# A change to a kernel

A Trainium2 kernel in raw Bass. Each change is traced through the code before it is run; then its result is given, and at the end why.

## The inputs

From the reference program:

~~~python
kernel_name = 'mk_flamingo_gated_d4_seqx_r8_c6f1cf'
~~~

The reference program's inputs, by name, type and shape:

~~~text
x: float32 [4, 256, 128]
ctx_1024: float32 [4, 256, 128]
mask_BxSxS2_bk0: bool [4, 256, 256]
g_xattn: float32 [4]
g_ffn: float32 [4]
L0_xattn_Wq: float32 [128, 128]
L0_xattn_Wk: float32 [128, 128]
L0_xattn_Wv: float32 [128, 128]
L0_xattn_Wo: float32 [128, 128]
L0_ffn_W_Q: float32 [128, 128]
L0_ffn_W_K: float32 [128, 128]
L0_ffn_W_O: float32 [128, 128]
L0_ffn_W_inv: float32 [128, 128]
L0_ffn_V_fwd: float32 [8, 128, 64]
L0_ffn_W_fwd: float32 [8, 128, 64]
L0_ffn_U_fwd: float32 [8, 128, 64]
L0_ffn_b_fwd: float32 [8, 128]
L0_ffn_V_inv: float32 [8, 128, 64]
L0_ffn_W_inv_exp: float32 [8, 128, 64]
L0_ffn_U_inv: float32 [8, 128, 64]
L0_ffn_b_inv: float32 [8, 128]
L0_ffn_router_w1: float32 [128, 128]
L0_ffn_router_b1: float32 [128]
L0_ffn_router_w2: float32 [8, 128]
L0_ffn_router_b2: float32 [8]
L0_ffn_alpha_bi: float32 []
L0_ffn_expert_bias: float32 [8]
L1_xattn_Wq: float32 [1024, 128]
L1_xattn_Wkv: float32 [2048, 128]
L1_xattn_Wo: float32 [128, 1024]
L1_xattn_nbias: float32 [1]
L1_ffn_centroids: float32 [8, 128]
L1_ffn_gamma: float32 [8, 128]
L1_ffn_beta: float32 [8, 128]
L1_ffn_W1: float32 [8, 512, 128]
L1_ffn_b1: float32 [8, 512]
L1_ffn_W2: float32 [8, 128, 512]
L1_ffn_b2: float32 [8, 128]
L2_ffn_kernel: float32 [128, 128]
L2_ffn_bias: float32 [128]
L2_ffn_a: float32 [128, 16]
L2_ffn_b: float32 [16, 128]
L3_xattn_ln_l_w: float32 [128]
L3_xattn_ln_l_b: float32 [128]
L3_xattn_ln_c_w: float32 [128]
L3_xattn_ln_c_b: float32 [128]
L3_xattn_Wq: float32 [128, 1024]
L3_xattn_Wkv: float32 [128, 2048]
L3_xattn_Wo: float32 [1024, 128]
L3_xattn_bo: float32 [128]
L3_ffn_gate_w: float32 [8, 128]
L3_ffn_gate_k: float32 [8, 128, 512]
L3_ffn_up_k: float32 [8, 128, 512]
L3_ffn_down_k: float32 [8, 512, 128]
L3_ffn_sh_gate: float32 [128, 256]
L3_ffn_sh_up: float32 [128, 256]
L3_ffn_sh_down: float32 [256, 128]
~~~

## The kernel

This version passes the check below. Parts that the changes do not touch are left out, as marked.

~~~python
from contextlib import ExitStack
import numpy as np
import concourse.bass as bass
from concourse import mybir
F32 = mybir.dt.float32
F32R = mybir.dt.float32r
U8 = mybir.dt.uint8
ALU = mybir.AluOpType
ACT = mybir.ActivationFunctionType
AX = mybir.AxisListType
P = 128
B, S, D = 4, 256, 128
T = B * S
NT = T // P
H = 16
HALF = 512
E = 8
BLK = 32
GH = P // BLK
NG = H // GH
DH8 = D // H
DH = 64
NQ = 4
QW = 4 * DH
NKT = 4
# ... lines 26 to 48 left out
W_SH = 768
NF = 4
class Order:
    def __init__(self, eng, sem):
        self.eng, self.sem = eng, sem
        self.base, self.i, self.per, self.local = 0, None, 0, 0
    def loop(self, i, per):
        self.i, self.per, self.local = i, per, 0
    def end(self, passes):
        assert self.local == self.per, (self.local, self.per)
        self.base += passes * self.per
        self.i, self.per, self.local = None, 0, 0
    def done(self, ins):
        ins.then_inc(self.sem, 1)
        if self.i is None:
            self.base += 1
        else:
            self.local += 1
        return ins
    def wait(self):
        self.eng.wait_ge(self.sem, self.base if self.i is None else self.i * self.per + (self.base + self.local))
    def step(self, ins):
        self.done(ins)
        self.wait()
class Signal:
# ... lines 74 to 80 stand in the diff
        def sb(name, shape, dt=F32):
            return stack.enter_context(nc.sbuf_tensor(name, shape, dt))
        def sem(name):
            return stack.enter_context(nc.semaphore(name))
        sm = sb("small_operands", [P, N_SMALL])
        res = sb("residual", [P, NT, D])
        xn = sb("normed_tokens", [P, NT, D])
        xf = sb("normed_t", [P, T])
        xh = sb("normed_t_high", [P, T], F32R)
        xl = sb("normed_t_low", [P, T], F32R)
        out_t = sb("sublayer_out_t", [P, T])
        ctok = sb("context_tokens", [P, NT, D])
        ch = sb("context_t_high", [P, T], F32R)
        cl = sb("context_t_low", [P, T], F32R)
        gate = sb("tanh_gates", [P, 8])
        mask_u8 = sb("mask_bytes", [P, 2 * T], U8)
# ... lines 97 to 103 left out
        rt = sb("ln_newton", [P, NT])
# ... lines 105 to 117 left out
        ps = stack.enter_context(nc.psum_tensor("banks", [P, 8, HALF], F32))
        def bank(i, n=1):
            return ps[:, i, :] if n == 1 else ps[:, i:i + n, :].rearrange("p a b -> p (a b)")
# ... lines 121 to 145 left out
        def signals(prefix, passes, **per):
            return {k: Signal(sem(f"{prefix}_{k}"), n, passes) for k, n in per.items()}
        def splits(m):
            return m - (m > 6)
        def norm_dve_tokens(dve, order, n, src, dst, meanwhile=None):
# ... lines 151 to 163 left out
            order.step(nc.vector.tensor_tensor(rt[:, :], rs[:, :], rs[:, :], ALU.mult))
            order.step(nc.vector.tensor_tensor(rt[:, :], rt[:, :], ve[:, :], ALU.mult))
            order.step(nc.vector.tensor_scalar(rt[:, :], rt[:, :], -0.5, 1.5, ALU.mult, ALU.add))
            order.step(nc.vector.tensor_tensor(rs[:, :], rs[:, :], rt[:, :], ALU.mult))
# ... lines 168 to 173 left out
        def norm_pe(pe, n, m, src=xn):
            for h in range(2):
                for t in range(4 * h, 4 * h + 4):
                    pe.wait_ge(s_xn, NT * n + t + 1)
                    last = nc.tensor.transpose(ps[:, 6 + h, (t % 4) * P:(t % 4 + 1) * P], src[:, t, :], ident)
# ... lines 179 to 190 left out
        def norm_dve_split(dve, order, m, hi, lo, from_bank=True):
            for h in range(2):
                dve.wait_ge(s_xf, 2 * m + h + 1)
                src = bank(6 + h) if from_bank else half(xf, h)
                if not from_bank:
                    order.step(nc.vector.tensor_copy(half(hi, h), src))
                nc.vector.tensor_tensor(half(lo, h), src, half(hi, h).bitcast(F32), ALU.subtract).then_inc(s_xs, 1)
        def back_pe(pe):
            for h in range(2):
                for t in range(4):
                    last = nc.tensor.transpose(ps[:, 6 + h, t * P:(t + 1) * P],
                                               out_t[:, (4 * h + t) * P:(4 * h + t + 1) * P], ident)
                last.then_inc(s_rt, 1)
        def tokens_pe(src, w):
            for h in range(2):
                for t in range(4):
                    last = nc.tensor.matmul(ps[:, 6 + h, t * P:(t + 1) * P],
                                            src[:, (4 * h + t) * P:(4 * h + t + 1) * P], w, start=True, stop=True)
                last.then_inc(s_rt, 1)
        def back_dve(dve, order, r, n, signal=None):
            for h in range(2):
# ... lines 212 to 215 left out
                if signal is None:
                    order.done(ins)
                else:
                    ins.then_inc(signal, 1)
            if signal is None:
                order.wait()
        A = signals("a", NG, w=2, q=4, hi=4, y=4, km=8, v=2, mx=16, red=16, m2=2, mt=2, yf=2, s=8, p=8, pv=8,
                    raw=2, rt=2, att=2)
# ... lines 224 to 226 left out
        a_km = [wr[:, 3072 + 1024 * j:4096 + 1024 * j] for j in range(GH)]
# ... lines 228 to 238 left out
        def small_passes(eng, slot):
            with eng.Fori(0, NG - 2) as i:
# ... lines 241 to 246 left out
        def small_pe(pe, c, m):
            def at(i, name, k):
                pe.wait_ge(A[name].sem, A[name].at(c, i, k))
            def project(i, x, k):
# ... lines 251 to 255 left out
                mm3(bank(5), (a_wh[:, k * P:(k + 1) * P], a_wl[:, k * P:(k + 1) * P]), src).then_inc(A["q"].sem, 1)
            def maxima(i, x, n):
                t, j0 = 4 * (x % 2) + n // 2, 2 * (n % 2)
                if n == 0:
                    at(i, "km", 4 * x + 4)
                if n >= 2:
                    at(i, "red", 8 * x + n - 1)
                for j in range(j0, j0 + 2):
                    last = nc.tensor.matmul(ps[:, 6 + n % 2, (j % 2) * S:(j % 2 + 1) * S],
                                            a_y[:, t * P:(t + 1) * P], a_km[j][:, (t // 2) * S:(t // 2 + 1) * S],
                                            start=True, stop=True)
                last.then_inc(A["mx"].sem, 1)
            def maxima_back(i, x):
                at(i, "m2", x + 1)
                for t in range(4):
                    last = nc.tensor.transpose(ps[:, 6, t * P:(t + 1) * P],
                                               a_m2[:, 4 * (x % 2) + t, :, :].rearrange("p j c -> p (j c)"), ident)
                last.then_inc(A["mt"].sem, 1)
            def scores(x, u):
                b, kb = 2 * (x % 2) + u // 2, u % 2
                for j in range(GH):
                    last = nc.tensor.matmul(ps[:, 2 * (u % 2) + j // 2, (j % 2) * S:(j % 2 + 1) * S],
                                            a_km[j][:, b * S + kb * P:b * S + (kb + 1) * P],
                                            a_yf[:, b * S:(b + 1) * S], start=True, stop=True)
                last.then_inc(A["s"].sem, 1)
            def values(i, x, u):
                if u == 0:
                    at(i, "v", x + 1)
                at(i, "p", 4 * x + u + 1)
                for j in range(GH):
                    last = nc.tensor.matmul(ps[BLK * j:BLK * (j + 1), 4, (u // 2) * S:(u // 2 + 1) * S],
                                            a_vg[:, 4 * (x % 2) + u, j, :], a_p[u % 2][:, j * S:(j + 1) * S],
                                            start=u % 2 == 0, stop=u % 2 == 1)
                last.then_inc(A["pv"].sem, 1)
            def sums_back(i, x):
                at(i, "raw", x + 1)
                for t in range(4 * (x % 2), 4 * (x % 2) + 4):
                    last = nc.tensor.transpose(ps[:, 5, (t % 4) * P:(t % 4 + 1) * P],
                                               a_raw[:, t * P:(t + 1) * P], ident)
                last.then_inc(A["rt"].sem, 1)
            def slot(i, x, asking, projecting, maxing):
# ... lines 297 to 299 left out
                at(i, "yf", x + 1)
# ... lines 301 to 305 left out
                values(i, x, 0)
# ... lines 307 to 310 left out
                values(i, x, 1)
                more(5)
                scores(x, 3)
                values(i, x, 2)
                more(6)
                values(i, x, 3)
# ... lines 317 to 322 left out
                if asking:
                    at(i, "att", x + 1)
# ... lines 325 to 337 left out
        def small_act(act, c):
# ... lines 339 to 344 left out
            def at(i, name, k):
                act.wait_ge(A[name].sem, A[name].at(c, i, k))
            def high(i, x, k, used=True):
# ... lines 348 to 350 left out
                nc.scalar.activation(half(a_hi, k), bank(5), ACT.Copy).then_inc(A["hi"].sem, 1)
            def value_tiles(i, x):
                t = slice(4 * (x % 2), 4 * (x % 2) + 4)
                nc.scalar.activation(a_vg[:, t, :, 0:DH8],
                                     vsrc[:, t, bass.ds((i + x // 2) * BLK, BLK)].rearrange("p t (j d) -> p t j d", j=GH),
                                     ACT.Copy).then_inc(A["v"].sem, 1)
            def slot(i, x, asking, projecting, maxing):
                for u in range(4):
# ... lines 359 to 361 left out
                    if u >= 2:
                        at(i, "pv", 4 * x + u - 1)
                    nc.scalar.activation(a_p[u % 2], bank(2 * (u % 2), 2), ACT.Exp,
                                         scale=float(1.0 / np.sqrt(np.float32(DH8)))).then_inc(A["p"].sem, 1)
                at(i, "pv", 4 * x + 4)
                nc.scalar.activation(half(a_raw, x % 2), bank(4), ACT.Copy).then_inc(A["raw"].sem, 1)
# ... lines 368 to 384 left out
        def small_weights(dve, c, i, raw, r0, loaded=None):
            if loaded is not None:
                dve.wait_ge(loaded, 16)
            wqk = raw[:, bass.ds(i * W_A + r0, 2 * P)]
            nc.vector.tensor_copy(a_wh, wqk).then_inc(A["w"].sem, 1)
            dve.wait_ge(A["w"].sem, A["w"].at(c, i, 1))
            nc.vector.tensor_tensor(a_wl, wqk, a_wh.bitcast(F32), ALU.subtract).then_inc(A["w"].sem, 1)
        def small_dve(dve, order, c, raw, r0, before_last=None):
            def at(i, name, k):
                dve.wait_ge(A[name].sem, A[name].at(c, i, k))
            def stack(i, x, k):
                at(i, "hi", 2 * x + k + 1)
                nc.vector.scalar_tensor_tensor(out=half((a_y, a_ky)[k], x % 2), in0=half(a_hi, k).bitcast(F32),
                                               scalar=col(("lo_q", "lo_k")[k]), in1=bank(5),
                                               op0=ALU.mult, op1=ALU.add).then_inc(A["y"].sem, 1)
            def masked_keys(i, x, heads=range(GH)):
                at(i, "y", 2 * x + 2)
                for j in heads:
                    nc.vector.tensor_scalar(half(a_km[j], x % 2), half(a_ky, x % 2).bitcast(F32), col("one_rows"),
                                            col("head", j, 1), ALU.add, ALU.mult).then_inc(A["km"].sem, 1)
            def largest(i, x, n):
                t, j0 = 4 * (x % 2) + n // 2, 2 * (n % 2)
                at(i, "mx", 8 * x + n + 1)
                nc.vector.tensor_reduce(a_nm[:, t, j0:j0 + 2], bank(6 + n % 2).rearrange("p (j k) -> p j k", j=2),
                                        AX.X, ALU.max, negate=True).then_inc(A["red"].sem, 1)
            def minus(i, x):
                h = x % 2
                at(i, "red", 8 * x + 8)
                nm = a_nm[:, 4 * h:4 * h + 4, :]
                hi = a_m2[:, 4 * h:4 * h + 4, :, 24]
                lo = a_m2[:, 4 * h:4 * h + 4, :, 25]
                order.step(nc.vector.tensor_copy(hi.bitcast(F32R), nm))
                nc.vector.tensor_tensor(lo.bitcast(F32R), nm, hi, ALU.subtract).then_inc(A["m2"].sem, 1)
            def queries(i, x):
                at(i, "mt", x + 1)
                nc.vector.tensor_tensor(half(a_yf, x % 2), bank(6), half(a_y, x % 2).bitcast(F32), ALU.add)\
                    .then_inc(A["yf"].sem, 1)
            def normalise(i, x):
                at(i, "rt", x + 1)
                h = x % 2
                sums = bank(5).rearrange("p (t j c) -> p t j c", t=4, j=GH)
                rec = a_rec[:, 4 * h:4 * h + 4, :]
                order.step(nc.vector.reciprocal(rec, sums[:, :, :, DH8]))
                nc.vector.tensor_tensor(
                    a_att[:, 4 * h:4 * h + 4, bass.ds(i * BLK, BLK)].rearrange("p t (j d) -> p t j d", j=GH),
                    sums[:, :, :, 0:DH8], rec.unsqueeze(3).to_broadcast((P, 4, GH, DH8)), ALU.mult)\
                    .then_inc(A["att"].sem, 1)
            def slot(i, x, asking, projecting, maxing):
# ... lines 433 to 441 left out
                if asking and x == 1:
                    small_weights(dve, c, i + 2, raw, r0)
# ... lines 444 to 458 left out
            small_weights(dve, c, 1, raw, r0)
# ... lines 460 to 475 left out
        def small_out_pe(pe):
            pe.wait_ge(A["att"].sem, A["att"].at(0, NG, 0))
            for h in range(2):
                for t in range(4 * h, 4 * h + 4):
                    last = nc.tensor.transpose(ps[:, h, (t % 4) * P:(t % 4 + 1) * P], a_att[:, t, :], ident)
# ... lines 481 to 487 left out
        W = signals("w", NQ, w=2, qk=8, eh=12, el=12, vp=4, va=4, s=8, y=8, p=8, ps=8, pv=8, pvc=4, dn=4,
                    rec=4, rb=4, at=4, o=4, acc=4)
# ... lines 490 to 498 left out
        def wide_passes(eng, body):
            with eng.Fori(0, NQ - 1) as i:
                body(i, True)
            body(NQ - 1, False)
        def wide_pe(pe, c, m, raw, r0):
            def at(i, name, k):
                pe.wait_ge(W[name].sem, W[name].at(c, i, k))
            def project(i, k):
                p, h = k // 2 % 2, k % 2
                at(i, "w", 2 * (k // 4) + 2)
                for n in range(2):
                    w = [t[:, n * QW + p * P:n * QW + (p + 1) * P] for t in w_w]
                    src = (half(ch, h), half(cl, h)) if n else (half(xh, h), half(xl, h))
                    if n == 1 and k in (3, 4, 5):
                        at(i, "el", 3 * k)
                    mm3(bank(6 + n), w, src).then_inc(W["qk"].sem, 1)
            def value_tiles(n):
                for t in range(2):
                    tile = slice((2 * (n % 4) + t) * P, (2 * (n % 4) + t + 1) * P)
                    last = mm3(ps[:, 6 + n % 2, t * QW:(t + 1) * QW], (ch[:, tile], cl[:, tile]),
                               [v[:, 2 * QW:3 * QW] for v in w_w])
                last.then_inc(W["vp"].sem, 1)
            def scores(i, g):
                b = g % 4
                if b % 2 == 0:
                    at(i, "el", 3 * (g // 2) + 3)
                if g >= 2:
                    at(i, "y", g - 1)
                for h in range(2):
                    for kb in range(2):
                        keys = slice(b * S + kb * P, b * S + (kb + 1) * P)
                        last = mm3(ps[:, 2 * (g % 2) + h, kb * S:(kb + 1) * S], [t[:, keys] for t in w_k[h]],
                                   [t[:, b * S:(b + 1) * S] for t in w_q])
                last.then_inc(W["s"].sem, 1)
            def values(i, g):
                b, p = g % 4, g // 4
                at(i, "p", g + 1)
                if g == 0:
                    at(i, "va", 4)
                elif g % 2 == 0:
                    at(i, "pvc", g // 2)
                for kb in range(2):
                    for h in range(2):
                        last = nc.tensor.matmul(ps[DH * h:DH * (h + 1), 4, (b % 2) * S:(b % 2 + 1) * S],
                                                w_v[:, 2 * b + kb, (2 * p + h) * DH:(2 * p + h + 1) * DH],
                                                w_p[g % 3][:, (2 * h + kb) * S:(2 * h + kb + 1) * S],
                                                start=kb == 0, stop=kb == 1)
                last.then_inc(W["pv"].sem, 1)
            def denominators(i, k):
                if k:
                    at(i, "at", k)
                at(i, "ps", 2 * k + 2)
                for h in range(2):
                    for b in range(2):
                        r = BLK * (2 * h + b)
                        last = nc.tensor.matmul(ps[r:r + BLK, 5, 0:S], w_ones, w_ps[b][:, h * S:(h + 1) * S],
                                                start=True, stop=True)
                last.then_inc(W["dn"].sem, 1)
            def spread(i, k):
                at(i, "rec", k + 1)
                for b in range(2):
                    last = nc.tensor.matmul(ps[:, 5, b * S:(b + 1) * S], col("spread", b * P, P), w_rec,
                                            start=True, stop=True)
                last.then_inc(W["rb"].sem, 1)
            def output(i, k):
                at(i, "at", k + 1)
                wo = raw[:, bass.ds(i * W_B + (r0 + 3 * QW + (k // 2) * P), P)]
                for t in range(4):
                    last = nc.tensor.matmul(ps[:, 6, t * P:(t + 1) * P], w_at[:, t * P:(t + 1) * P], wo,
                                            start=True, stop=True)
                last.then_inc(W["o"].sem, 1)
            def body(i, ahead):
                for g in range(8):
                    k = g // 2
                    values(i, g)
                    if g + 2 < 8 or ahead:
                        scores(i, g + 2)
                    if g % 2 == 0:
                        if k >= 1:
                            spread(i, k - 1)
                        if k < 2 or ahead:
                            at(i, "acc", (0, 0, 1, 2)[k])
                            if k == 0:
                                at(i, "va", 4)
                            if k == 1:
                                at(i, "el", 7)
                            project(i, k + 2)
                        if g == 6 and ahead:
                            at(i, "el", 16)
                            value_tiles(4)
                    else:
                        denominators(i, k)
                        if k == 3 and ahead:
                            at(i, "el", 18)
                            value_tiles(5)
                        if k == 1:
                            at(i, "el", 10)
                        elif k == 2:
                            at(i, "acc", 1)
                            if ahead:
                                at(i, "el", 13)
                        elif k == 3:
                            at(i, "acc", 2)
                            if ahead:
                                at(i, "va", 5)
                        if k >= 1:
                            output(i, k - 1)
                at(i, "acc", 3)
# ... lines 607 to 609 left out
                if ahead:
                    at(i, "va", 6)
                    value_tiles(7)
                    at(i, "va", 7)
# ... lines 614 to 616 left out
            for n in range(4):
                if n < 2:
                    at(0, "el", (1, 3)[n])
                else:
                    at(0, "va", n - 1)
                value_tiles(n)
            at(0, "va", 4)
# ... lines 624 to 627 left out
            at(0, "el", 6)
            wide_passes(pe, body)
        def wide_act(act, c, func, bias):
            def at(i, name, k):
                act.wait_ge(W[name].sem, W[name].at(c, i, k))
            def high(i, k):
# ... lines 634 to 636 left out
                at(i, "qk", 2 * k + 1)
                nc.scalar.activation(half(w_q[0], h), bank(6), ACT.Copy).then_inc(W["eh"].sem, 1)
                at(i, "qk", 2 * k + 2)
                for j in range(2):
                    rows = slice(DH * j, DH * (j + 1))
                    nc.scalar.activation(half(w_k[j][0], h)[rows, :], ps[rows, 7, :], ACT.Copy)\
                        .then_inc(W["eh"].sem, 1)
            def sums(i, k):
                at(i, "pv", 2 * k + 2)
                if k:
                    at(i, "at", k)
                nc.scalar.activation(w_pv, bank(4), ACT.Copy).then_inc(W["pvc"].sem, 1)
            def value_tiles(i, n):
                if n >= 4:
                    at(i, "pv", 6 if n < 6 else 8)
                at(i, "vp", n + 1)
                m = n % 4
                nc.scalar.activation(w_v[:, 2 * m:2 * m + 2, :].rearrange("p t c -> p (t c)"),
                                     bank(6 + n % 2), ACT.Copy).then_inc(W["va"].sem, 1)
            def weights(i, g):
                at(i, "y", g + 1)
                p = w_p[g % 8 % 3]
                nc.scalar.activation(p, p, func, bias=bias, scale=0.125).then_inc(W["p"].sem, 1)
# ... lines 660 to 693 left out
        def wide_pool(pool, c):
            def add(i, g):
                pool.wait_ge(W["p"].sem, W["p"].at(c, i, g + 1))
                if g >= 2:
                    pool.wait_ge(W["dn"].sem, W["dn"].at(c, i, g // 2))
                v = w_p[g % 8 % 3].rearrange("p (h k q) -> p h k q", h=2, k=2)
                nc.gpsimd.tensor_tensor(w_ps[g % 2].rearrange("p (h q) -> p h q", h=2), v[:, :, 0, :],
                                        v[:, :, 1, :], ALU.add).then_inc(W["ps"].sem, 1)
# ... lines 702 to 707 left out
        def wide_weights(dve, c, i, raw, r0, loaded=None):
            if loaded is not None:
                dve.wait_ge(loaded, 16)
            qkv = raw[:, bass.ds(i * W_B + r0, 3 * QW)]
            nc.vector.tensor_copy(w_w[0], qkv).then_inc(W["w"].sem, 1)
            dve.wait_ge(W["w"].sem, W["w"].at(c, i, 1))
            nc.vector.tensor_tensor(w_w[1], qkv, w_w[0].bitcast(F32), ALU.subtract).then_inc(W["w"].sem, 1)
        def wide_dve(dve, order, c, raw, r0):
            def at(i, name, k):
                dve.wait_ge(W[name].sem, W[name].at(c, i, k))
            def low(i, k):
                h = k % 2
                at(i, "eh", 3 * k + 1)
                nc.vector.tensor_tensor(half(w_q[1], h), bank(6), half(w_q[0], h).bitcast(F32), ALU.subtract)\
                    .then_inc(W["el"].sem, 1)
                at(i, "eh", 3 * k + 3)
                for j in range(2):
                    rows = slice(DH * j, DH * (j + 1))
                    nc.vector.tensor_tensor(half(w_k[j][1], h)[rows, :], ps[rows, 7, :],
                                            half(w_k[j][0], h)[rows, :].bitcast(F32), ALU.subtract)\
                        .then_inc(W["el"].sem, 1)
            def bound(i, g):
                at(i, "s", g + 1)
                if g >= 3:
                    at(i, "ps", g - 2 if g < 8 else g - 1)
                v = w_p[g % 8 % 3].rearrange("p (h c) -> p h c", h=2)
                s = ps[:, 2 * (g % 2):2 * (g % 2) + 2, :]
# ... lines 735 to 740 left out
                ins.then_inc(W["y"].sem, 1)
            def reciprocal(i, k):
                at(i, "dn", k + 1)
                if c == 0:
                    order.step(nc.vector.tensor_scalar(w_den, ps[:, 5, 0:S], IEPS, None, ALU.add))
                    nc.vector.reciprocal(w_rec, w_den).then_inc(W["rec"].sem, 1)
                else:
                    nc.vector.reciprocal(w_rec, ps[:, 5, 0:S]).then_inc(W["rec"].sem, 1)
            def normalise(i, k):
                at(i, "rb", k + 1)
                at(i, "pvc", k + 1)
                nc.vector.tensor_tensor(w_at, w_pv, bank(5), ALU.mult).then_inc(W["at"].sem, 1)
            def add(i, k):
                at(i, "o", k + 1)
                at(i, "acc", k)
                h = k % 2
                r = xn[:, 4 * h:4 * h + 4, :].rearrange("p t d -> p (t d)")
                nc.vector.tensor_tensor(r, r, bank(6), ALU.add).then_inc(W["acc"].sem, 1)
            def body(i, ahead):
                for k in range(4):
# ... lines 761 to 768 left out
                    if k == 1 and ahead:
                        at(i, "qk", 8)
                        wide_weights(dve, c, i + 1, raw, r0)
# ... lines 772 to 780 left out
            per = 4 if c == 0 else 0
            with dve.Fori(0, NQ - 1) as i:
                order.loop(i, per)
# ... lines 784 to 802 left out
        def split_stack(order, w, at, last=False):
            hi, lo = stk[:, :, at:at + E], stk[:, :, at + E:at + 2 * E]
            order.step(nc.vector.tensor_copy(hi.bitcast(F32R), w))
            ins = nc.vector.tensor_tensor(lo.bitcast(F32R), w, hi, ALU.subtract)
# ... lines 807 to 828 left out
        def logits_pe(src, w, k):
            for t in range(NT):
                last = nc.tensor.matmul(ps[:, k, t * E:(t + 1) * E], src[:, t * P:(t + 1) * P], w, start=True, stop=True)
            last.then_inc(s_lg, 1)
        def stack_pe(pe, n):
            pe.wait_ge(s_st, n + 1)
            for t in range(NT):
                last = nc.tensor.transpose(ps[0:BLK, 6 + t // 4, (t % 4) * P:(t % 4 + 1) * P], stk[:, t, :], ident)
            last.then_inc(s_sk, 1)
        def stack_act(act, n, wt):
            act.wait_ge(s_sk, n + 1)
            nc.scalar.activation(wt[0:BLK, :], ps[0:BLK, 6:8, :].rearrange("p a b -> p (a b)"), ACT.Copy).then_inc(s_wt, 1)
        F = signals("f0", NKT, w=8, x=4, yw=4, xs=4, z=4, u=4, acc=4)
# ... lines 842 to 857 left out
        def f0_passes(eng, body):
            with eng.Fori(0, NKT - 1) as i:
                body(i, True)
            body(NKT - 1, False)
        def f0_pe(pe, m):
# ... lines 863 to 881 left out
            def at(i, name, k):
                pe.wait_ge(F[name].sem, F[name].at(0, i, k))
            def products(i, n):
# ... lines 885 to 887 left out
                if n >= 2:
                    at(i, "xs", n - 1)
                    at(i, "z", n - 1)
                q, k = ((f_q, f_k), (f_iq, f_ik))[br]
                mm3(bank(h), [v[:, 0:P] for v in f_vw[br]], [half(v, h) for v in q]).then_inc(F["x"].sem, 1)
                mm3(bank(2 + h), [v[:, P:2 * P] for v in f_vw[br]], [half(v, h) for v in k])
                nc.tensor.matmul(bank(4 + h), f_sel[br], half(f_wt, h), start=True, stop=True)\
                    .then_inc(F["yw"].sem, 1)
            def out(i, n):
                br, h = n // 2, n % 2
                at(i, "z", n + 1)
                if n >= 2:
                    at(i, "acc", n - 1)
                nc.tensor.matmul(bank(6 + h), f_u[br], f_zz[h], start=True, stop=True).then_inc(F["u"].sem, 1)
# ... lines 902 to 909 left out
            pe.wait_ge(F["acc"].sem, F["acc"].at(0, NKT, 0))
# ... lines 911 to 915 left out
        def f0_act(act):
# ... lines 917 to 927 left out
            with act.Fori(0, NKT) as i:
                for n in range(4):
                    act.wait_ge(F["x"].sem, F["x"].at(0, i, n + 1))
                    if n >= 2:
                        act.wait_ge(F["z"].sem, F["z"].at(0, i, n - 1))
                    nc.scalar.activation(f_xs[n % 2], bank(n % 2), ACT.Copy).then_inc(F["xs"].sem, 1)
# ... lines 934 to 936 left out
        def clear_pool(pool, n, t, *values):
            for v, x in values:
# ... lines 939 to 942 left out
        def f0_dve(dve, order):
# ... lines 944 to 956 left out
            for br in range(2):
# ... lines 958 to 960 left out
                src = ps[:, 6 + br, 0:NT * E].rearrange("p (t e) -> p t e", t=NT)
# ... lines 962 to 973 left out
            def at(i, name, k):
                dve.wait_ge(F[name].sem, F[name].at(0, i, k))
            def weights(i, br):
                base = i * (2 * W_F0) + (RF0 + br * W_F0)
                vw = raw_a[:, bass.ds(base, 2 * P)]
                nc.vector.tensor_copy(f_vw[br][0], vw).then_inc(F["w"].sem, 1)
                nc.vector.tensor_copy(f_u[br], raw_a[:, bass.ds(base + 2 * P, P)]).then_inc(F["w"].sem, 1)
                nc.vector.tensor_copy(f_sel[br], raw_a[:, bass.ds(base + 3 * P, P)]).then_inc(F["w"].sem, 1)
                at(i, "w", 4 * br + 1)
                nc.vector.tensor_tensor(f_vw[br][1], vw, f_vw[br][0].bitcast(F32), ALU.subtract)\
                    .then_inc(F["w"].sem, 1)
            def weigh(i, n):
                h = n % 2
                at(i, "xs", n + 1)
                at(i, "yw", n + 1)
# ... lines 989 to 991 left out
                nc.vector.tensor_tensor(f_zz[h], f_z[h], bank(4 + h), ALU.mult).then_inc(F["z"].sem, 1)
            def add(i, n):
                h = n % 2
                at(i, "u", n + 1)
                nc.vector.tensor_tensor(half(out_t, h), half(out_t, h), bank(6 + h), ALU.add)\
                    .then_inc(F["acc"].sem, 1)
# ... lines 998 to 1013 left out
            dve.wait_ge(F["acc"].sem, F["acc"].at(0, NKT, 0))
            dve.wait_ge(s_fb, 1)
            nc.vector.tensor_tensor(out_t[:, :], out_t[:, :], bank(6, 2), ALU.add).then_inc(s_fo, 1)
        G = signals("f1", E // 2, w=10, up=16, a=16, al=16, dn=16, cb=2, cc=2, t=4, acc=4)
# ... lines 1018 to 1028 left out
        def passes(eng, body):
            with eng.Fori(0, PASSES - 1) as i:
                body(i, False)
            body(PASSES - 1, True)
        def f1_shifts_pe(pe):
            pe.wait_ge(ld["f1"], 16)
            for e in range(E):
                for f in range(NF):
                    last = nc.tensor.matmul(ps[:, 4, e * NF + f:e * NF + f + 1],
# ... lines 1038 to 1040 left out
        def f1_pe(pe, m):
            pe.wait_ge(s_xf, 2 * m + 2)
            logits_pe(xf, col("centroids"), 5)
            def up(i, n):
                s, h, f = n // 8, n // 4 % 2, n % 4
                if n % 8 == 0:
                    pe.wait_ge(G["w"].sem, G["w"].at(0, i, 5 * s + 5))
                pe.wait_ge(G["a"].sem, G["a"].at(0, i, max(0, n - 2)))
                mm3(ps[:, (0, 1, 2, 7)[n % 4], :], [v[:, f * P:(f + 1) * P] for v in g_w[s % 2]],
                    (half(xh, h), half(xl, h))).then_inc(G["up"].sem, 1)
            def body(i, last_pass):
                def at(name, k):
                    pe.wait_ge(G[name].sem, G[name].at(0, i, k))
                def down(n):
                    s, h, f = n // 8, n // 4 % 2, n % 4
                    at("al", n + 1)
# ... lines 1057 to 1060 left out
                    last.then_inc(G["dn"].sem, 1)
                for n in range(16):
                    if n + 2 < 16 or not last_pass:
                        up(i, n + 2)
                    if n % 8 == 2:
                        s = n // 8
                        at("cc", s)
                        for h in range(2):
                            last = nc.tensor.matmul(bank(5 + h), g_sel[s], half(g_wt, h), start=True, stop=True)
                        last.then_inc(G["cb"].sem, 1)
                    down(n)
            pe.wait_ge(s_xs, 2 * splits(m) + 2)
            up(0, 0)
            up(0, 1)
            stack_pe(pe, 1)
            pe.wait_ge(s_wt, 2)
            passes(pe, body)
            pe.wait_ge(G["acc"].sem, G["acc"].at(0, PASSES, 0))
            back_pe(pe)
        def f1_act(act):
            softmax_act(act, 2, scale=-1.0)
            stack_act(act, 1, g_wt)
            def body(i, last_pass):
                def at(name, k):
                    act.wait_ge(G[name].sem, G[name].at(0, i, k))
                for n in range(16):
                    s, f = n // 8, n % 4
                    at("up", n + 1)
                    at("al", max(0, n - 3))
                    at("dn", max(0, n - 3))
                    b, hidden = g_b1[s][:, f:f + 1], bank((0, 1, 2, 7)[n % 4])
                    nc.scalar.activation(g_af[n % 4], hidden, ACT.Relu, bias=b).then_inc(s_act, 1)
                    nc.scalar.activation(g_a[n % 4][0], hidden, ACT.Relu, bias=b).then_inc(G["a"].sem, 1)
                    if n % 8 == 4:
                        at("cb", s + 1)
                        at("t", 2 * s)
                        nc.scalar.activation(g_cw, bank(5, 2), ACT.Copy).then_inc(G["cc"].sem, 1)
            passes(act, body)
        def f1_pool(pool):
            def body(i, last_pass):
                for n in range(4):
                    h = n % 2
                    pool.wait_ge(G["t"].sem, G["t"].at(0, i, n + 1))
                    pool.wait_ge(G["acc"].sem, G["acc"].at(0, i, max(0, n - 1)))
                    nc.gpsimd.tensor_tensor(half(out_t, h), half(out_t, h), g_t[h], ALU.add).then_inc(G["acc"].sem, 1)
            passes(pool, body)
        def f1_piece(dve, i, s, k):
# ... lines 1108 to 1111 left out
            (hi, lo), gam = g_w[s], expert("gamma", 1)
            if k == 0:
                ins = nc.vector.tensor_scalar(hi[:, 0:512], w1, gam, None, ALU.mult)
            elif k == 1:
                ins = nc.vector.tensor_copy(hi[:, 512:1024], w2)
            elif k == 2:
                dve.wait_ge(G["w"].sem, G["w"].at(0, i, 5 * s + 1))
                ins = nc.vector.scalar_tensor_tensor(out=lo[:, 0:512], in0=w1, scalar=gam,
                                                     in1=hi[:, 0:512].bitcast(F32), op0=ALU.mult, op1=ALU.subtract)
            elif k == 3:
                dve.wait_ge(G["w"].sem, G["w"].at(0, i, 5 * s + 2))
                ins = nc.vector.tensor_tensor(lo[:, 512:1024], w2, hi[:, 512:1024].bitcast(F32), ALU.subtract)
# ... lines 1124 to 1126 left out
            ins.then_inc(G["w"].sem, 1)
# ... lines 1128 to 1131 left out
        def f1_shifts_dve(dve, order):
            dve.wait_ge(s_gb, 1)
            order.step(nc.vector.tensor_copy(g_shift, ps[:, 4, 0:E * NF]))
            f1_piece(dve, 0, 0, 4)
        def f1_dve(dve, order):
            dve.wait_ge(s_lg, 3)
            order.step(nc.vector.tensor_copy(lg, ps[:, 5, 0:NT * E].rearrange("p (t e) -> p t e", t=NT)))
# ... lines 1139 to 1146 left out
            def body(i, last_pass):
                def at(name, k):
                    dve.wait_ge(G[name].sem, G[name].at(0, i, k))
                for n in range(16):
                    s, h, f = n // 8, n // 4 % 2, n % 4
                    at("a", n + 1)
                    at("dn", max(0, n - 3))
                    nc.vector.tensor_tensor(g_a[n % 4][1], g_af[n % 4], g_a[n % 4][0].bitcast(F32), ALU.subtract)\
                        .then_inc(G["al"].sem, 1)
# ... lines 1156 to 1159 left out
                    if 2 <= n % 8 <= 6 and not (s == 1 and last_pass):
                        k = n % 8 - 2
                        if k == 0:
                            at("dn", 8 * s)
                            at("cb", s)
# ... lines 1165 to 1169 left out
            def weigh(dve, i, q):
                s, h = q // 2, q % 2
                dve.wait_ge(G["dn"].sem, G["dn"].at(0, i, 4 * q + 4))
                dve.wait_ge(G["cc"].sem, G["cc"].at(0, i, s + 1))
                dve.wait_ge(G["acc"].sem, G["acc"].at(0, i, max(0, q - 1)))
                b2 = sm[:, bass.ds(i * 2 + (s + SMALL["b2"][0]), 1)]
                nc.vector.scalar_tensor_tensor(out=g_t[h], in0=bank(3 + h), scalar=b2, in1=half(g_cw, h),
                                               op0=ALU.add, op1=ALU.mult).then_inc(G["t"].sem, 1)
            passes(dve, body)
# ... lines 1179 to 1184 left out
        def quant_pe(pe):
            nc.tensor.matmul(ps[:, 4, 0:D], col("lora_a"), col("lora_b"), start=True, stop=True).then_inc(s_ql, 1)
        def quant_dve_max(dve):
            nc.vector.tensor_reduce(q_s[0][:, :], col("quant_w"), AX.X, ALU.max, apply_absolute_value=True).then_inc(s_qm, 1)
        def quant_dve(dve, order):
# ... lines 1190 to 1198 left out
            nc.vector.tensor_tensor(w, w, ps[:, 4, 0:D], ALU.add).then_inc(s_qw, 1)
        K = signals("f3", E // 2, w=10, gu=16, sg=16, a=16, ah=16, al=16, dn=16, cb=2, cc=2, t=4, acc=4)
# ... lines 1201 to 1211 left out
        def f3_pe(pe, m):
# ... lines 1213 to 1215 left out
            def up(i, n, shared=False):
                s, h, f, nf = (SHARED if shared else FULL)[n % 16]
                if h == 0 and f == 0:
                    if shared:
                        pe.wait_ge(s_kw, 2)
                    else:
                        pe.wait_ge(K["w"].sem, K["w"].at(0, i, 5 * (n // 8) + 5))
                pe.wait_ge(K["a"].sem, K["a"].at(0, i, max(0, n - 1)))
# ... lines 1224 to 1226 left out
                last.then_inc(K["gu"].sem, 1)
            def body(i, last_pass, shared):
                steps = SHARED if shared else FULL
                def at(name, k):
                    pe.wait_ge(K[name].sem, K[name].at(0, i, k))
                def down(n):
                    s, h, f, nf = steps[n]
                    at("al", n + 1)
# ... lines 1235 to 1237 left out
                    mm3(bank(4 + h), [v[:, c0:c0 + P] for v in k_w[s]], k_a[n % 2], start=f == 0, stop=f == nf - 1)\
                        .then_inc(K["dn"].sem, 1)
                for n in range(len(steps)):
                    if n + 2 < len(steps) or not shared:
                        up(i, n + 2, shared or (last_pass and n + 2 >= 16))
                    if n % 8 == 3 and not shared:
                        s = n // 8
                        at("cc", s)
                        for h in range(2):
                            last = nc.tensor.matmul(bank(6 + h), k_sel[s], half(k_wt, h), start=True, stop=True)
                        last.then_inc(K["cb"].sem, 1)
                    down(n)
            up(0, 0)
            up(0, 1)
# ... lines 1252 to 1257 left out
            pe.wait_ge(K["acc"].sem, K["acc"].at(0, PASSES, 2))
            back_pe(pe)
        def f3_act(act):
            softmax_act(act, 3)
            stack_act(act, 2, k_wt)
            def body(i, shared):
                steps = SHARED if shared else FULL
                def at(name, k):
                    act.wait_ge(K[name].sem, K[name].at(0, i, k))
                def high(n):
                    at("a", n + 1)
                    at("dn", max(0, n - 1))
                    nc.scalar.activation(k_a[n % 2][0], k_af[n % 2], ACT.Copy).then_inc(K["ah"].sem, 1)
                for n in range(len(steps)):
                    at("gu", n + 1)
                    at("a", max(0, n - 1))
                    nc.scalar.activation(k_sg[n % 2], bank(n % 2), ACT.Silu).then_inc(K["sg"].sem, 1)
                    if n >= 1:
                        high(n - 1)
                    if n % 8 == 5 and not shared:
                        s = n // 8
                        at("cb", s + 1)
                        at("t", 2 * s)
                        nc.scalar.activation(k_cw, bank(6, 2), ACT.Copy).then_inc(K["cc"].sem, 1)
# ... lines 1282 to 1286 left out
        def f3_pool(pool):
            def body(i, count):
                for n in range(count):
                    h = n % 2
                    pool.wait_ge(K["t"].sem, K["t"].at(0, i, n + 1))
                    pool.wait_ge(K["acc"].sem, K["acc"].at(0, i, max(0, n - 1)))
                    nc.gpsimd.tensor_tensor(half(out_t, h), half(out_t, h), k_t[h], ALU.add).then_inc(K["acc"].sem, 1)
# ... lines 1294 to 1296 left out
        def f3_piece(dve, i, s, k):
            w = raw_b[:, bass.ds(i * (2 * W_F3) + s * W_F3, W_F3)]
            hi, lo = k_w[s]
            c = slice(768 * (k % 2), 768 * (k % 2 + 1))
            if k < 2:
                ins = nc.vector.tensor_copy(hi[:, c], w[:, c])
            elif k < 4:
                dve.wait_ge(K["w"].sem, K["w"].at(0, i, 5 * s + k - 1))
                ins = nc.vector.tensor_tensor(lo[:, c], w[:, c], hi[:, c].bitcast(F32), ALU.subtract)
            else:
                ins = nc.vector.tensor_copy(k_sel[s], sm[:, bass.ds(i * (2 * P) + (s * P + SMALL["sel_e"][0]), P)])
            ins.then_inc(K["w"].sem, 1)
# ... lines 1309 to 1312 left out
        def f3_dve(dve, order):
            dve.wait_ge(s_lg, 4)
            order.step(nc.vector.tensor_copy(lg, ps[:, 5, 0:NT * E].rearrange("p (t e) -> p t e", t=NT)))
# ... lines 1316 to 1325 left out
            def body(i, last_pass, shared):
                steps = SHARED if shared else FULL
                def at(name, k):
                    dve.wait_ge(K[name].sem, K[name].at(0, i, k))
                def low(n):
                    at("ah", n + 1)
                    at("dn", max(0, n - 1))
                    nc.vector.tensor_tensor(k_a[n % 2][1], k_af[n % 2], k_a[n % 2][0].bitcast(F32), ALU.subtract)\
                        .then_inc(K["al"].sem, 1)
                def weigh(q):
                    h = q % 2
                    at("dn", (2 if shared else 4) * (q + 1))
                    at("acc", max(0, q - 1))
                    if shared:
                        ins = nc.vector.tensor_copy(k_t[h], bank(4 + h))
                    else:
                        at("cc", q // 2 + 1)
                        ins = nc.vector.tensor_tensor(k_t[h], bank(4 + h), half(k_cw, h), ALU.mult)
                    ins.then_inc(K["t"].sem, 1)
                for n in range(len(steps)):
                    at("sg", n + 1)
                    at("al", max(0, n - 1))
                    at("ah", max(0, n - 1))
                    nc.vector.tensor_tensor(k_af[n % 2], k_sg[n % 2], bank(2 + n % 2), ALU.mult).then_inc(K["a"].sem, 1)
                    if n >= 1:
                        low(n - 1)
                    if not shared:
# ... lines 1353 to 1355 left out
                        if 2 <= n % 8 <= 6:
                            k = n % 8 - 2
                            if k == 0:
                                at("dn", 8 * s)
                                at("cb", s)
# ... lines 1361 to 1364 left out
                            elif k < 2:
                                w = raw_b[:, E * W_F3:E * W_F3 + W_SH]
                                hi, lo = k_w[0][0][:, 0:W_SH], k_w[0][1][:, 0:W_SH]
                                if k == 0:
                                    ins = nc.vector.tensor_copy(hi, w)
                                else:
                                    dve.wait_ge(s_kw, 1)
                                    ins = nc.vector.tensor_tensor(lo, w, hi.bitcast(F32), ALU.subtract)
                                ins.then_inc(s_kw, 1)
                    elif n == 3:
                        weigh(0)
                low(len(steps) - 1)
                weigh(1 if shared else 3)
            with dve.Fori(0, PASSES - 1) as i:
                body(i, False, False)
            body(PASSES - 1, True, False)
            body(PASSES, True, True)
        def split_ctx(dve, order):
            dve.wait_ge(ld["ctx_t"], 16)
            order.step(nc.vector.tensor_copy(ch[:, :], out_t[:, :]))
            nc.vector.tensor_tensor(cl[:, :], out_t[:, :], ch[:, :].bitcast(F32), ALU.subtract).then_inc(s_ctx, 1)
        def mask_cap(dve, order):
            dve.wait_ge(ld["mask"], 16)
            order.step(nc.vector.tensor_scalar(w_floor, col("nbias"), -8.0, None, ALU.mult))
            flat_cap = raw_b[:, CAP:CAP + 2 * T]
            order.step(nc.vector.tensor_scalar(flat_cap, mask_u8[:, :], -BIG, BIG, ALU.mult, ALU.add))
            order.step(nc.vector.tensor_scalar(flat_cap, flat_cap, w_floor, None, ALU.add))
        block = stack.enter_context(nc.Block())
        @block.sync
        def _(sp):
            def load(dst, src, name):
                sp.dma_start(dst, src).then_inc(ld[name], 16)
            load(res[:, :, :], x, "x")
            load(sm[:, :], small, "small")
            load(out_t[:, :], ctx_t, "ctx_t")
            load(raw_a[:, RA0:RA0 + NG * W_A], wa0, "a0")
            load(raw_a[:, RF0:RF0 + 2 * NKT * W_F0], wf0, "f0")
            load(mask_u8[:, :], mask, "mask")
# ... lines 1403 to 1408 stand in the diff
            sp.wait_ge(G["w"].sem, G["w"].at(0, PASSES, 0))
            load(raw_a[:, RB3:RB3 + NQ * W_B], wb3, "b3")
            sp.wait_ge(W["acc"].sem, W["acc"].at(0, NQ, 0))
            sp.wait_ge(A["w"].sem, A["w"].at(1, NG, 0))
            load(raw_b[:, :], wf3, "f3")
            sp.wait_ge(s_res, 2)
            sp.dma_start(out, res[:, :, :]).then_inc(s_out, 16)
            sp.wait_ge(s_out, 16)
        @block.gpsimd
        def _(pool):
            nc.gpsimd.memset(mhalf[:, :], -0.5).then_inc(s_init, 1)
            pool.wait_ge(s_init, 1)
            norm_pool(pool, 0)
            small_pool(pool, 0)
            quant_pool(pool)
            norm_pool(pool, 1)
            clear_pool(pool, 0, 3, (f_ones, 1.0), (f_wt.bitcast(F32), 0.0), (stk, 0.0))
            norm_pool(pool, 2)
            wide_pool_init(pool, 0, 2)
            wide_pool(pool, 0)
            norm_pool(pool, 3)
            clear_pool(pool, 1, 5, (g_wt.bitcast(F32), 0.0), (stk, 0.0))
            f1_pool(pool)
            small_pool(pool, 1)
            norm_pool(pool, 4)
            norm_pool(pool, 5)
            norm_pool(pool, 6)
            norm_pool(pool, 7)
            norm_pool(pool, 8)
            wide_pool_init(pool, 1, 8)
            wide_pool(pool, 1)
            norm_pool(pool, 9)
            clear_pool(pool, 2, 6, (k_wt.bitcast(F32), 0.0))
            f3_pool(pool)
        @block.scalar
        def _(act):
            act.wait_ge(ld["small"], 16)
            nc.scalar.activation(gate[:, :], col("gates"), ACT.Tanh).then_inc(s_gate, 1)
            norm_act(act, 0, f32=False, high=xh)
            act.wait_ge(s_vp, 1)
            nc.scalar.activation(a_vall, bank(0, 2), ACT.Copy).then_inc(s_va, 1)
            small_act(act, 0)
            small_out_act(act)
            norm_act(act, 1, high=xh)
            f0_act(act)
            norm_act(act, 2, f32=False, high=xh)
            wide_act(act, 0, ACT.Square, col("nbias"))
            norm_act(act, 3, high=xh)
            f1_act(act)
            norm_act(act, 4, f32=False, high=xh)
            small_act(act, 1)
            norm_act(act, 5, w=col("ln_c_w"), b=col("ln_c_b"))
            norm_act(act, 6)
            norm_act(act, 7, w=col("ln_l_w"), b=col("ln_l_b"))
            wide_act(act, 1, ACT.Exp, 0.0)
            norm_act(act, 8, high=xh)
            f3_act(act)
        @block.vector
        def _(dve):
            order = Order(dve, s_dve)
            dve.wait_ge(ld["small"], 16)
            quant_dve_max(dve)
            dve.wait_ge(ld["x"], 16)
            norm_dve_tokens(dve, order, 0, res, xn, lambda: small_weights(dve, 0, 0, raw_a, RA0, ld["a0"]))
            norm_dve_split(dve, order, 0, xh, xl)
            split_ctx(dve, order)
            dve.wait_ge(s_gate, 1)
            small_dve(dve, order, 0, raw_a, RA0, lambda: (f0_weights(dve, order), mask_cap(dve, order)))
            quant_dve(dve, order)
            back_dve(dve, order, 0, 0)
            norm_dve_tokens(dve, order, 1, res, xn)
            norm_dve_split(dve, order, 1, xh, xl)
            f0_dve(dve, order)
            back_dve(dve, order, 1, 1)
            norm_dve_tokens(dve, order, 2, res, xn, lambda: wide_weights(dve, 0, 0, raw_b, RB1, ld["b1"]))
            norm_dve_split(dve, order, 2, xh, xl)
            order.step(nc.vector.memset(xn[:, :, :], 0.0))
            wide_dve(dve, order, 0, raw_b, RB1)
            dve.wait_ge(W["acc"].sem, W["acc"].at(0, NQ, 0))
# ... lines 1488 to 1497 left out
            dve.wait_ge(A["att"].sem, A["att"].at(1, NG, 0))
# ... lines 1499 to 1502 left out
                r = xn[:, 4 * h:4 * h + 4, :]
                order.done(nc.vector.tensor_tensor(r, bank(6 + h).rearrange("p (t d) -> p t d", t=4),
                                                   col("quant_bias").unsqueeze(1).to_broadcast((P, 4, D)), ALU.add))
            order.wait()
            tokens_in(dve, order, 5, xn)
            norm_dve_tokens(dve, order, 7, res, xn, lambda: wide_weights(dve, 1, 0, raw_a, RB3, ld["b3"]))
            norm_dve_tokens(dve, order, 8, xn, xn)
            norm_dve_split(dve, order, 7, xh, xl, False)
            order.step(nc.vector.tensor_copy(xn[:, :, :], col("bo").unsqueeze(1).to_broadcast((P, NT, D))))
            wide_dve(dve, order, 1, raw_a, RB3)
            dve.wait_ge(W["acc"].sem, W["acc"].at(1, NQ, 0))
            tokens_in(dve, order, 6, xn)
            norm_dve_tokens(dve, order, 9, res, xn, lambda: f3_first(dve))
            norm_dve_split(dve, order, 8, xh, xl)
            f3_dve(dve, order)
            back_dve(dve, order, 4, 7, s_res)
        @block.tensor
        def _(pe):
            pe.wait_ge(ld["small"], 16)
            norm_pe(pe, 0, 0)
            pe.wait_ge(ld["ctx_t"], 16)
            for t in range(NT):
                last = nc.tensor.matmul(ps[:, t // 4, (t % 4) * P:(t % 4 + 1) * P], out_t[:, t * P:(t + 1) * P],
                                        col("wv0"), start=True, stop=True)
            last.then_inc(s_vp, 1)
            pe.wait_ge(s_va, 1)
            pe.wait_ge(s_ctx, 1)
            small_pe(pe, 0, 0)
            quant_pe(pe)
            small_out_pe(pe)
            norm_pe(pe, 1, 1)
            f0_pe(pe, 1)
            norm_pe(pe, 2, 2)
            wide_pe(pe, 0, 2, raw_b, RB1)
            f1_shifts_pe(pe)
            norm_pe(pe, 3, 3)
# ... lines 1539 to 1578 left out
        at, width = SMALL[name]
# ... lines 1580 to 1664 left out
~~~

## The check

Each version is built for the chip and then run in the instruction-level simulator with its race detector on. The run must end, and the outputs must be finite and agree with the reference within bounds. A version can fail by a data race, a semaphore race, a deadlock, NaN or inf, wrong values, a read of memory that it has not written, or a refusal by the build. The simulator fills memory that was never written with NaN and refuses most reads of bytes that still belong to an earlier tile.

## Change 1, to the kernel above

~~~diff
--- before.py
+++ after.py
@@ -74,7 +74,7 @@
     def __init__(self, sem, per, passes):
         self.sem, self.per, self.passes = sem, per, passes
     def at(self, call, i, k):
-        return i * self.per + (call * self.per * self.passes + k)
+        return i * self.per + (call * self.per * self.passes + k + 1)
 def build(nc, x, ctx_tok, ctx_t, mask, small, wa0, wf0, wb1, wf1, wa2, wb3, wf3, out):
     stack = ExitStack()
     with stack:
@@ -1403,6 +1403,9 @@
             load(raw_b[:, RB1:RB1 + NQ * W_B], wb1, "b1")
             load(ctok[:, :, :], ctx_tok, "ctx_tok")
             load(raw_b[:, RA2:RA2 + NG * W_A], wa2, "a2")
+            for use in (A, F, W, G, K):
+                for signal in use.values():
+                    sp.sem_inc(signal.sem, 1)
             sp.wait_ge(A["w"].sem, A["w"].at(0, NG, 0))
             sp.wait_ge(F["w"].sem, F["w"].at(0, NKT, 0))
             load(raw_a[:, :], wf1, "f1")
~~~

### Trace

1. The hunks.
   - Hunk 1: `Signal.at` returns one more than before. It affects every wait threshold built through `.at` on the signal sets A, F, W, G and K, at every call, pass and k.
   - Hunk 2: on the sync queue, after the "a2" load and before `sp.wait_ge(A["w"].sem, ...)`, `sp.sem_inc(signal.sem, 1)` runs once for each semaphore of A, F, W, G and K. No buffer, bank or shape changes.

2. Arithmetic of hunk 1. `A["w"]` has per=2 and NG passes (NG = H // GH = 4). `at(0, 0, 1)` was 1 and is now 2; `at(0, 2, 2)` was 6 and is now 7; `at(1, NG, 0)` was 4*2 + 8 = 16 and is now 17. The bias is a single 1 for the whole kernel and the threshold rises by a single 1 in both calls, so the totals agree: 16 producer increments plus 1 gives 17. The counts are consistent from first pass to last.

3. Does anything starve? Before the new increments the sync queue holds only `load(...)` calls, whose `dma_start` is issued without a printed wait. The first wait on that queue, `sp.wait_ge(A["w"].sem, ...)`, stands after the loop. In `small_weights`, DVE increments w to 1 and then waits for 2; the SP increment supplies the missing one. Waits that were trivial, such as `G["a"].at(0, i, max(0, n - 2))` at n=0, become >= 1, and SP meets them too. No cycle arises, so deadlock closes on the position of the loop.

4. Can a consumer pass too early? A wait for k+1 needs at least k producer increments, because SP contributes at most one. If SP is late, k+1 producer increments are needed. Data protection is therefore no weaker in count, and wrong values do not follow from the arithmetic.

5. Who increments each semaphore now? In the printed code each of these signals has one producing engine: `W["vp"]` from PE, `W["va"]` from ACT, `W["el"]` from DVE, `G["acc"]` from Pool. SP is now a second incrementer. Is its increment ordered against the producer's, so that the set of increments meeting a wait is fixed?

6. Trace `W["vp"]`, call 0. PE in its prologue: for n=0 it waits `at(0, "el", 1)`, now 2, then `value_tiles(0)` ends with `.then_inc(W["vp"].sem, 1)`. For n=1 it waits `at(0, "el", 3)`, now 4, and `value_tiles(1)` increments again. Neither trip waits on "va"; that starts at n=2. ACT `value_tiles(i, 0)` waits `at(i, "vp", 1)`, now vp >= 2.
   - Meeting one: SP's 1 plus PE's first increment.
   - Meeting two: PE's first and second increments, SP's not yet landed.
   
   Both are possible unless SP's vp increment is ordered before PE's second.

7. Does something order it? The `el` waits need SP's increment of `W["el"]`, but the `signals("w", ...)` order is w, qk, eh, el, vp, so SP increments el before vp. Seeing el says nothing about vp. SP program order after the loop reaches other engines through `load(raw_a[:, :], wf1, "f1")`, whose semaphore PE waits on in `f1_shifts_pe`, after `wide_pe` call 0. The "b3" and "f3" loads come later still. The Trainium skill states that engines have their own instruction streams and synchronize only through semaphores, so nothing printed orders SP's vp increment before PE's. SP usually reaches the loop early, but time is not an ordering edge. The suspicion stands.

8. Other places of the same kind. In `f1_act`, n=3 waits `at("al", max(0, n - 3))`, now al >= 1: either SP's increment or DVE's first `.then_inc(G["al"].sem, 1)` for n=0 can meet it. DVE reaches that increment after seeing G["a"], and SP increments a before al, so al stays unordered. `F["x"]` is alike: products n=0 and n=1 both increment it from PE, with the printed buffer-reuse guards beginning at n >= 2, while ACT waits x >= 2; some of those lines are left out.

9. Does a self-wait such as A["w"] escape? There DVE blocks at 2 after one increment, so only SP can complete it, and SP is ordered from then on. That closes for A["w"] only; vp and al have no such gate on their producers.

10. Weighing. Counts balance, no wait starves and each consumer still sees enough producer increments, so neither a hang nor wrong numbers is expected. What is broken is that a semaphore formerly counted by one engine now takes an unordered increment from SP, and waits such as ACT's vp >= 2 and al >= 1 can be met by different increments. The run is forecast to fail as a semaphore race, the missing ordering being present on every schedule.

Verdict before the run: it fails with a semaphore race (chance of passing: 10 in 100).

### Result

The version failed with a semaphore race.

~~~text
SemaphoreRace: DVE (I-1813) increments semaphore 136:a_km from 5 to 6 and is not ordered after PE (I-4506)'s wait for it >= 5, which can be met by SP (I-65) (incremented it to 1) and also by this update: on hardware the wait may pass after either.
~~~

## Trying a fix

Steps 5 and 7 found it: SP is a second, unordered incrementer. On a_km, SP's I-65 and DVE's I-1813 (5 to 6) can each complete PE's wait for 5 at I-4506. Every producer of the five sets must start after SP's increments.

~~~diff
--- before.py
+++ after.py
@@ -1390,4 +1390,5 @@
             order.step(nc.vector.tensor_scalar(flat_cap, mask_u8[:, :], -BIG, BIG, ALU.mult, ALU.add))
             order.step(nc.vector.tensor_scalar(flat_cap, flat_cap, w_floor, None, ALU.add))
+        s_biased = sem("signals_biased")
         block = stack.enter_context(nc.Block())
         @block.sync
@@ -1407,4 +1408,5 @@
                 for signal in use.values():
                     sp.sem_inc(signal.sem, 1)
+            sp.sem_inc(s_biased, 1)
             sp.wait_ge(A["w"].sem, A["w"].at(0, NG, 0))
             sp.wait_ge(F["w"].sem, F["w"].at(0, NKT, 0))
@@ -1420,4 +1422,5 @@
         @block.gpsimd
         def _(pool):
+            pool.wait_ge(s_biased, 1)
             nc.gpsimd.memset(mhalf[:, :], -0.5).then_inc(s_init, 1)
             pool.wait_ge(s_init, 1)
@@ -1446,4 +1449,5 @@
         @block.scalar
         def _(act):
+            act.wait_ge(s_biased, 1)
             act.wait_ge(ld["small"], 16)
             nc.scalar.activation(gate[:, :], col("gates"), ACT.Tanh).then_inc(s_gate, 1)
@@ -1470,4 +1474,5 @@
         def _(dve):
             order = Order(dve, s_dve)
+            dve.wait_ge(s_biased, 1)
             dve.wait_ge(ld["small"], 16)
             quant_dve_max(dve)
@@ -1522,4 +1527,5 @@
         @block.tensor
         def _(pe):
+            pe.wait_ge(s_biased, 1)
             pe.wait_ge(ld["small"], 16)
             norm_pe(pe, 0, 0)
~~~

Each compute queue now starts after SP's increments. PE's wait for 5 counts SP's one and DVE's first four, and DVE's fifth follows both. SP issues only loads before its loop, so the gate cannot deadlock. One semaphore is added, and the printed sets leave room within the 256 on the core, of which some are reserved. The remaining risk is a left-out threshold that bypasses `.at`, or an increment that the detector does not order along SP's queue. Chance of passing: 88 in 100.

The patched version passed the check.

The pass confirms that `s_biased`, raised behind SP's loop and awaited on four queues, cures the race; the patched version was not run on a chip. The bias stays. The gates also hold back work that touches none of the five sets, such as `quant_dve_max`, until SP's loop is done. "Every producer of the five sets must start after" is too strong: in `small_weights` DVE's own wait already forces SP's increment. No run tested the four gates separately.

## Why change 1 failed

A wait for at least a count tolerates an increment it did not count where that increment is ordered after the wait, or after the increments it counted. That rule is the checker's. Before the change, one producer's queue order supplied it for `A["km"]`. By the code's arithmetic, each such threshold still includes the old number of producer increments. The data stays protected, so only the checker objects; a chip was not run.

The trace in hindsight. The forecast was right. Step 5 decided it, asking whether SP as second incrementer is ordered; the result confirms it on `a_km`, which the trace never named, and the patched version passes once that order is supplied.

Step 8 is false: "either SP's increment or DVE's first" for al. ACT already waits al >= 1 at n=0, before its first `G["a"]` increment, and DVE needs a >= 2 before its first al. At least one ACT increment is in that 2, so only SP can meet al >= 1.

Step 9, "vp and al have no such gate", is false for al for the same reason, and its "closes for A["w"] only" passes over `W["w"]`, whose self-wait in `wide_weights` has the same form. Step 10's claim that al >= 1 "can be met by different increments" falls with it.

Steps 6 and 7 on vp rest partly on ACT's left-out order, and F["x"] on left-out lines; the message names neither pair. Step 7's "The `el` waits need SP's increment" is false for the first of them: el >= 2 can be met by two of the three increments that DVE's `low` makes, as step 4 allows. The suspicion on vp does not rest on it. The balanced counts of steps 2 to 4 stand.

To carry over. When a bias increment is added to semaphores, check for each wait that every increment it does not count is ordered after the wait, or after the increments that it counts, the bias among them; matching totals do not fix which increment meets a wait. For each suspected wait, look first for an earlier wait that only the bias increment can meet.
